# A change to a kernel

A Trainium2 kernel in raw Bass. Each change is traced through the code before it is run; then its result is given, and at the end why.

## The kernel

This version passes the check below. Parts that the changes do not touch are left out, as marked.

~~~python
from contextlib import ExitStack
import numpy as np
import concourse.bass as bass
from concourse import mybir
P = 128
ALU = mybir.AluOpType
ACT = mybir.ActivationFunctionType
AX_X = mybir.AxisListType.X
F32 = mybir.dt.float32
F32R = mybir.dt.float32r
BF16 = mybir.dt.bfloat16
U32 = mybir.dt.uint32
GRAY = (0.2989, 0.587, 0.114)
EPS = 1e-5
MASKED = -3.0e38
CAP_FACTOR = 1.25
NOWHERE = 1 << 20
def vit_tower_kernel(
    nc: bass.Bass,
    x: bass.AP,
    scharr: bass.AP,
    Wq: bass.AP,
# ... lines 23 to 31 left out
):
    B, CH, S, D = x.shape
    E, _, F = W1.shape
    DC, SC, FC = D // P, S // P, F // P
    T = B * S
    CAP = int(CAP_FACTOR * T / E)
    TAPS = 3
    REACH = P + 2
    SPAN = P + 4
    PAD_COLS = D + TAPS - 1
    ROW = D + 2
    SLOTS = [(i, min(P, CAP - i)) for i in range(0, CAP, P)]
    NS = len(SLOTS)
    SCALE = float(D) ** -0.5
    assert D == 2 * P and S == 2 * P and CH == 3 and F % P == 0
    dispatched = nc.dram_tensor("dispatched", [E * CAP, ROW], F32, kind="Internal").ap()
    out_rows = out.rearrange("b s d -> (b s) d")
    with ExitStack() as ctx:
        def sb(name, shape, dt=F32):
            return ctx.enter_context(nc.sbuf_tensor(name, shape, dt))
        def sem(name):
            return ctx.enter_context(nc.semaphore(name))
        bank = [ctx.enter_context(nc.psum_tensor(f"bank{i}", [P, 512], F32)) for i in range(8)]
        BIAS_OUT = 64
# ... lines 56 to 59 left out
        TAP_COLS = 2 * TAPS * TAPS
# ... lines 61 to 65 left out
        minus_half = sb("minus_half", [P, 4])
# ... lines 67 to 78 left out
        VG, XG, VCOLS = D, D + E, D + 2 * E + 2
        side = sb("side", [P, DC, VCOLS - D])
        const_gate = sb("const_gate", [P, E])
        WCOLS = DC * F + FC * D
        PIECE = WCOLS // 4
# ... lines 84 to 88 left out
        def halves(start, *dims):
            n = int(np.prod(dims))
            names = "abc"[:len(dims)]
            cut = f"p ({' '.join(names)}) -> p {' '.join(names)}"
            sizes = dict(zip(names, dims))
            return [t[:, start:start + n].rearrange(cut, **sizes) for t in (attn_hi, attn_lo)]
# ... lines 95 to 98 left out
        GRAY_AT = 3 * DC * S + DC * (D + VCOLS)
# ... lines 100 to 102 left out
        BAND = TAPS * 2 * SPAN
# ... lines 104 to 106 left out
        PIX, MASK, EIN = 2 * CH * SC * D, TAPS * SPAN, E * NS * ROW
# ... lines 108 to 112 left out
        red = sb("red", [P, 2, SC, D])
        tokens_mem = sb("tokens_mem", [P, max(12 * D, 4 * NS * D)])
        edges_abs = tokens_mem[:, 0:4 * D].rearrange("p (c f s) -> p c f s", c=DC, f=2)
        xT = sb("xT", [P, 2, DC, S])
# ... lines 117 to 139 left out
        TR = 3
# ... lines 141 to 156 left out
        slot = sb("slot", [P, TR, SC], U32)
        ein = images[:, 0:EIN].rearrange("p (e j r) -> p e j r", e=E, j=NS)
        einT_hi = sb("einT_hi", [P, 2, DC, CAP], F32R)
        einT_lo = sb("einT_lo", [P, 2, DC, CAP], F32R)
        def hidden_halves(n):
            if n >= FC * (E - 1) + 2:
                c = slice((n % FC) * CAP, (n % FC + 1) * CAP)
                return w_hi[:, E % 2, c], w_lo[:, E % 2, c]
            return h_hi[:, n % 3, :], h_lo[:, n % 3, :]
        h_hi = sb("h_hi", [P, 3, CAP], F32R)
        h_lo = sb("h_lo", [P, 3, CAP], F32R)
        sums = sb("sums", [P, DC, CAP])
        slot_index = tokens_mem[:, 8 * D:8 * D + CAP]
        placed = sb("placed", [P, SC])
        def pick(b, s):
            return sums[:, s, :] if b == B - 1 else tokens_mem[:, s * CAP:(s + 1) * CAP]
        SUM_BANKS, TURNED, LAST_BANKS = (4, 5), ((2, 0), (2, D), (6, 0)), (3, 7, 4)
        y = tokens_mem[:, 0:2 * NS * D].rearrange("p (b j d) -> p b j d", b=2, j=NS)
        ystats = sb("ystats", [P, NS, 6])
        ymv = sb("ymv", [P, NS, 2])
        yve = sb("yve", [P, NS])
        ynmean = sb("ynmean", [P, NS])
        yrstd = sb("yrstd", [P, 2, NS])
        ynmr = sb("ynmr", [P, 2, NS])
        z = tokens_mem[:, 2 * NS * D:4 * NS * D].rearrange("p (b j d) -> p b j d", b=2, j=NS)
        taps_in = sem("taps_in")
        wr_in = sem("wr_in")
        mean_done = sem("mean_done")
        pick_ready = sem("pick_ready")
        early_turned = sem("early_turned")
        blue_ready = sem("blue_ready")
        warm_ready = sem("warm_ready")
        wr_centred = sem("wr_centred")
        gate_in_ready = sem("gate_in_ready")
        tallied = sem("tallied")
        row_ready = sem("row_ready")
        taps_spread = sem("taps_spread")
        scaled_ready = sem("scaled_ready")
        part_ready = sem("part_ready")
        bias_in = sem("bias_in")
        consts_in = sem("consts_in")
        attn_w_in = sem("attn_w_in")
        wv_in = sem("wv_in")
        still_ready = sem("still_ready")
        w_in = [sem(f"w_in{i}") for i in range(2)]
        pix_in = [sem(f"pix_in{i}") for i in range(2)]
        first_pix = sem("first_pix")
        blanked = sem("blanked")
        rows_out = [sem(f"rows_out{i}") for i in range(TR)]
        lone_out = [sem(f"lone_out{i}") for i in range(2)]
        ein_in = [sem(f"ein_in{i}") for i in range(E)]
        z_out = [sem(f"z_out{i}") for i in range(2)]
        pool_const = sem("pool_const")
        pool_step = sem("pool_step")
# ... lines 211 to 267 left out
        yrstd_ready = sem("yrstd_ready")
        z_ready = sem("z_ready")
        block = ctx.enter_context(nc.Block())
        dispatched_w = dispatched.rearrange("(k p) r -> p k r", p=P)
        BLANKS = 4
        KB = E * CAP // P // BLANKS
        L = B - 1
        @block.sync
        def _(sp):
            def load_picture(b):
                if b >= 2:
                    sp.wait_ge(gray_ready, b - 1)
                sp.dma_start(pix[:, b % 2].rearrange("p c s d -> p (c s) d"),
                             x[b].rearrange("c (s p) d -> p (c s) d", p=P)).then_inc(pix_in[b % 2], 16)
            def load_first(e):
                if e >= 2:
                    sp.wait_ge(w_lo_ready, 4 * (e - 1))
                sp.dma_start(w_raw[:, e % 2, 0:DC * F].rearrange("p (c f) -> p c f", c=DC),
                             W1[e].rearrange("(c p) f -> p c f", p=P)).then_inc(w_in[e % 2], 16)
            def load_second(e):
                sp.dma_start(w_raw[:, e % 2, DC * F:WCOLS].rearrange("p (c d) -> p c d", c=FC),
                             W2[e].rearrange("(c p) d -> p c d", p=P)).then_inc(w_in[e % 2], 16)
            def store_lone(b):
                sp.wait_ge(lone_ready, b + 1)
                sp.dma_start(out_rows[b * S:(b + 1) * S].rearrange("(s p) d -> p s d", p=P), lone[:, b % 2]
                             ).then_inc(lone_out[b % 2], 16)
            def load_rows(e):
                full = CAP // P
                sp.dma_start(ein[:, e, 0:full, :],
                             dispatched[e * CAP:e * CAP + full * P].rearrange("(j p) r -> p j r", p=P)
                             ).then_inc(ein_in[e], 16)
                sp.dma_start(ein[0:CAP - full * P, e, full, :],
                             dispatched[e * CAP + full * P:(e + 1) * CAP]).then_inc(ein_in[e], 16)
            def fill_table(k):
                sp.dma_start(dispatched_w[:, k * KB:(k + 1) * KB, :],
                             blank[:, :].unsqueeze(1).broadcast_to([P, KB, ROW])).then_inc(blanked, 16)
# ... lines 304 to 340 left out
            for i in range(2):
                sp.wait_ge(lone_out[i], 16 * (B // 2))
                sp.wait_ge(z_out[i], 16 * NS * (E // 2))
        @block.gpsimd
        def _(pool):
            steps = [0]
            def step(ins):
                steps[0] += 1
                ins.then_inc(pool_step, 1)
            def settle():
                pool.wait_ge(pool_step, steps[0])
            def link(ins):
                step(ins)
                settle()
# ... lines 355 to 384 left out
            settle()
            pool.memset(minus_half[:, 0:4], -0.5).then_inc(pool_const, 1)
            def scale_rows(b):
                pool.wait_ge(var_ready, b + 1)
                if b >= 2:
                    pool.wait_ge(t_ready, SC * (b - 1))
                    pool.wait_ge(lexp_ready, b - 1)
                link(pool.tensor_tensor(rstd[:, b % 2], ve[:, :], minus_half[:, 0:SC], ALU.pow))
                pool.tensor_tensor(nmr[:, b % 2], nmean[:, :], rstd[:, b % 2], ALU.mult).then_inc(rstd_ready, 1)
            def number_rows(b):
                if b >= TR:
                    pool.wait_ge(rows_out[b % TR], 16 * SC * (b // TR))
                step(pool.tensor_copy(trow[:, b % TR, :, D + 1:D + 2].bitcast(U32),
                                      token_id[:, SC * b:SC * b + SC].unsqueeze(2)))
            def scale_lone(b):
                link(pool.tensor_tensor(v2[:, :], rstd[:, b % 2], rstd[:, b % 2], ALU.mult))
                link(pool.tensor_tensor(v2n[:, :], v2[:, :], mv[:, :, 1], ALU.mult))
                link(pool.tensor_scalar(v2e[:, :], v2n[:, :], 1.0, EPS / 4, ALU.mult, ALU.add))
                if b >= 2:
                    pool.wait_ge(lone_ready, b - 1)
                pool.tensor_tensor(lone_scale[:, b % 2], v2e[:, :], minus_half[:, 0:SC], ALU.pow
                                   ).then_inc(lone_scale_ready, 1)
            def gate_tokens(b):
                pool.wait_ge(rowc_ready, b + 1)
                if b >= 2:
                    pool.wait_ge(onehot_ready, b - 1)
                pool.tensor_tensor(gate_in[:, b % 2], val[:, b % 2, :, XG:XG + E],
                                   const_gate[:, :].unsqueeze(1).broadcast_to([P, SC, E]), ALU.add
                                   ).then_inc(gate_in_ready, 1)
            def tally(b):
                pool.wait_ge(onehot_ready, b + 1)
                if b >= 1:
                    pool.wait_ge(tallied, b)
                link(pool.tensor_tensor(onehots[:, b + 1, :], onehots[:, b, :], onehot[:, b % 2, 0, :], ALU.add))
                pool.tensor_tensor(onehots[:, b + 1, :], onehots[:, b + 1, :], onehot[:, b % 2, 1, :], ALU.add
                                   ).then_inc(tallied, 1)
            def scatter(b):
                pool.wait_ge(slot_ready, b + 1)
                pool.wait_ge(factor_ready, b + 1)
                settle()
                if b == 0:
                    pool.wait_ge(blanked, 16 * BLANKS)
                if b == L - 1:
                    pool.wait_ge(ein_in[0], 32)
                for s in range(SC):
                    pool.indirect_dma_start(
                        dispatched, bass.IndirectOffsetOnAxis(ap=slot[:, b % TR, s:s + 1], axis=0),
                        trow[:, b % TR, s, :], None, bounds_check=E * CAP - 1, oob_is_err=False
                    ).then_inc(rows_out[b % TR], 16)
            def add_blue(b):
                pool.wait_ge(blue_ready, b - 1)
                pool.wait_ge(warm_ready, b - 1)
                pool.tensor_tensor(red[:, b % 2], red[:, b % 2], pix[:, b % 2, 2], ALU.add).then_inc(gray_ready, 1)
# ... lines 438 to 455 left out
            def scale_out(e):
                pool.wait_ge(yvar_ready, e + 1)
                if e >= 2:
                    pool.wait_ge(z_ready, e - 1)
                link(pool.tensor_tensor(yrstd[:, e % 2], yve[:, :], minus_half[:, 0:NS], ALU.pow))
                pool.tensor_tensor(ynmr[:, e % 2], ynmean[:, :], yrstd[:, e % 2], ALU.mult).then_inc(yrstd_ready, 1)
            def scatter_tile(e, j):
                n = SLOTS[j][1]
                pool.indirect_dma_start(
                    out_rows, bass.IndirectOffsetOnAxis(ap=ein[0:n, e, j, D + 1:D + 2].bitcast(U32), axis=0),
                    z[0:n, e % 2, j, :], None, bounds_check=T - 1, oob_is_err=False
                ).then_inc(z_out[e % 2], 16)
            def scatter_out(e):
                if e == 0:
                    for i in range(2):
                        pool.wait_ge(lone_out[i], 16 * (B // 2))
                pool.wait_ge(z_ready, e + 1)
                for j in range(NS):
                    scatter_tile(e, j)
            for e in range(E - 1):
                scale_out(e)
                if e < E - 2:
                    scatter_out(e)
            def scale_last(j):
                e, c = E - 1, slice(j, j + 1)
                pool.wait_ge(yvar_ready, E + j)
                link(pool.tensor_tensor(yrstd[:, e % 2, c], yve[:, c], minus_half[:, c], ALU.pow))
                pool.tensor_tensor(ynmr[:, e % 2, c], ynmean[:, c], yrstd[:, e % 2, c], ALU.mult
                                   ).then_inc(yrstd_ready, 1)
            scale_last(0)
            scatter_out(E - 2)
            for j in range(NS):
                if j + 1 < NS:
                    scale_last(j + 1)
                pool.wait_ge(z_ready, E + j)
                scatter_tile(E - 1, j)
        @block.scalar
        def _(act):
            def scale_blue(b):
                act.wait_ge(pix_in[b % 2], 16 * (b // 2 + 1))
                act.activation(pix[:, b % 2, 2], pix[:, b % 2, 2], ACT.Copy, scale=GRAY[2] / GRAY[0]
                               ).then_inc(blue_ready, 1)
            def gray_high(b):
                act.wait_ge(gray_ready, b + 1)
                if b >= 2:
                    act.wait_ge(conv_done, DC * (b - 1))
                act.activation(gray_hi[:, b % 2, :, 1:D + 1], red[:, b % 2], ACT.Copy).then_inc(gray_hi_ready, 1)
            def band_high():
                act.wait_ge(band_ready, 2)
                act.activation(band_hi[:, :, :, :], band[:, :, :, :], ACT.Copy).then_inc(band_hi_ready, 1)
            def edges(b, c):
                if b >= 1:
                    act.wait_ge(xT_ready, b)
                act.wait_ge(conv_done, DC * b + c + 1)
                act.activation(edges_abs[:, c].rearrange("p f s -> p (f s)"), bank[c][:, :], ACT.Abs
                               ).then_inc(edges_ready, 1)
            def tokens_high(b):
                act.wait_ge(xT_ready, b + 1)
                if b >= 2:
                    act.wait_ge(scores_done, b - 1)
                act.activation(xT_hi[:, b % 2], xT[:, b % 2], ACT.Copy).then_inc(xT_hi_ready, 1)
            def project_keys(b):
                act.wait_ge(y_done, b + 1)
                if b >= 1:
                    act.wait_ge(scores_done, b)
                for c in range(DC):
                    ins = act.activation(yT_hi[:, c, :], bank[3][:, c * S:(c + 1) * S], ACT.Identity,
                                         bias=key_bias[:, c:c + 1])
                ins.then_inc(yT_hi_ready, 1)
            def project_values(b):
                act.wait_ge(v_done, b + 1)
                if b >= 2:
                    act.wait_ge(attn_done, b - 1)
                    act.wait_ge(gate_in_ready, b - 1)
                for s in range(SC):
                    act.activation(val[:, b % 2, s, :], bank[s][:, 0:VCOLS - 2], ACT.Copy)
            def row_constant(b):
                if b >= 1:
                    act.wait_ge(nbias_ready, SC * b)
                for s in range(SC):
                    ins = act.activation(rowc[:, s:s + 1], bank[s][:, VCOLS - 2:VCOLS - 1], ACT.Identity,
                                         bias=bias_dot[:, 0:1], scale=SCALE)
                ins.then_inc(rowc_ready, 1)
            def probs(b):
                if b >= 1:
                    act.wait_ge(pT_done, b)
                for s in range(SC):
                    n = (s + 1) * P
                    act.wait_ge(nbias_ready, SC * b + s + 1)
                    ins = act.activation(prob[:, s, 0:n], score[:, s, 0:n], ACT.Exp, bias=nbias[:, s:s + 1],
                                         scale=-1.0, accum_out=psumr[:, b % 2, s:s + 1])
                ins.then_inc(probs_ready, 1)
            def prob_t(b):
                act.wait_ge(pT_done, b + 1)
                if b >= 1:
                    act.wait_ge(attn_done, b)
                act.activation(probT[:, :], bank[7][:, 0:S + P], ACT.Copy).then_inc(probT_ready, 1)
            def norm_rows(b):
                act.wait_ge(rstd_ready, b + 1)
                if b >= TR:
                    act.wait_ge(rows_out[b % TR], 16 * SC * (b // TR))
                for s in range(SC):
                    act.activation(trow[:, b % TR, s, 0:D], resid[:, b % 2, s, :], ACT.Identity,
                                   bias=nmr[:, b % 2, s:s + 1], scale=rstd[:, b % 2, s:s + 1]).then_inc(t_ready, 1)
            def norm_lone(b):
                act.wait_ge(lone_scale_ready, b + 1)
                act.wait_ge(t_ready, SC * (b + 1))
                if b >= 2:
                    act.wait_ge(lone_out[b % 2], 16 * (b // 2))
                for s in range(SC):
                    ins = act.activation(lone[:, b % 2, s, :], trow[:, b % TR, s, 0:D], ACT.Copy,
                                         scale=lone_scale[:, b % 2, s:s + 1])
                ins.then_inc(lone_ready, 1)
            def route_exp(b):
                act.wait_ge(lsub_ready, b + 1)
                if b >= 1:
                    act.wait_ge(factor_ready, b)
                for s in range(SC):
                    ins = act.activation(lexp[:, s, :], lsub[:, s, :], ACT.Exp, scale=rstd[:, b % 2, s:s + 1],
                                         accum_out=lsum[:, s:s + 1])
                ins.then_inc(lexp_ready, 1)
            def split_high(n):
                e, k = divmod(n, 4)
                c = slice(k * PIECE, (k + 1) * PIECE)
                act.wait_ge(w_in[e % 2], 32 * (e // 2 + 1))
                if e >= 2:
                    act.wait_ge(h_used, FC * (e - 1))
                act.activation(w_hi[:, e % 2, c], w_raw[:, e % 2, c], ACT.Copy).then_inc(w_hi_ready, 1)
# ... lines 584 to 588 left out
            for dx in range(TAPS):
                for f in range(2):
                    tap = f * TAPS * TAPS + dx
                    ins = act.activation(band[:, dx, f, :], tap_mask[:, 0], ACT.Copy, scale=half_taps[:, tap:tap + 1])
                ins.then_inc(part_ready, 1)
            band_high()
# ... lines 595 to 604 left out
            for i in range(B):
# ... lines 606 to 610 left out
                if i + 2 < B:
                    scale_blue(i + 2)
                else:
                    split_high(i + 2 - B)
                if i >= 2:
# ... lines 616 to 633 left out
            def ein_t(e):
                if e >= 2:
                    act.wait_ge(h_done, FC * (e - 1))
                for c, b in enumerate((3, 7) if e else (0, 1)):
                    act.wait_ge(einT_done, DC * e + c + 1)
                    act.activation(einT_hi[:, e % 2, c, :], bank[b][:, 0:CAP], ACT.Copy).then_inc(einT_hi_ready, 1)
            def hidden(e, j):
                n = FC * e + j
                act.wait_ge(h_done, n + 1)
                if n >= 3:
                    act.wait_ge(h_used, min(n - 2, FC * (E - 1)))
                act.activation(hidden_halves(n)[0], bank[n % 2][:, 0:CAP], ACT.Relu).then_inc(h_hi_ready, 1)
            def store_sums(e):
                if e >= 1:
                    act.wait_ge(turned, e)
                for c in range(DC):
                    if c < DC - 1:
                        act.wait_ge(chunk_done, (DC - 1) * e + c + 1)
                    else:
                        act.wait_ge(h_used, FC * (e + 1))
                    act.activation(sums[:, c, :], bank[SUM_BANKS[c]][:, 0:CAP], ACT.Copy).then_inc(sum_ready, 1)
            def norm_out(e):
                act.wait_ge(yrstd_ready, e + 1)
                if e >= 2:
                    act.wait_ge(z_out[e % 2], 16 * NS * (e // 2))
                for j, (_, n) in enumerate(SLOTS):
                    ins = act.activation(z[0:n, e % 2, j, :], y[0:n, e % 2, j, :], ACT.Identity,
                                         bias=ynmr[0:n, e % 2, j:j + 1], scale=yrstd[0:n, e % 2, j:j + 1])
                ins.then_inc(z_ready, 1)
            ein_t(0)
            for e in range(E):
                for j in range(FC):
                    hidden(e, j)
                    if j == 0:
                        split_high(4 * e + 3)
                    if e >= 1 and j == 1:
                        store_sums(e - 1)
                    if e >= 2 and j == 2:
                        norm_out(e - 2)
                    if e == E - 1 and j == 7:
                        norm_out(e - 1)
                    if e + 1 < E:
                        if j in (3, 4, 7):
                            split_high(4 * (e + 1) + (3, 4, 7).index(j))
                        if j == 5:
                            ein_t(e + 1)
            e = E - 1
            act.wait_ge(z_out[e % 2], 16 * NS * (e // 2))
            for j, (_, n) in enumerate(SLOTS):
                act.wait_ge(yrstd_ready, E + j)
                act.activation(z[0:n, e % 2, j, :], y[0:n, e % 2, j, :], ACT.Identity,
                               bias=ynmr[0:n, e % 2, j:j + 1], scale=yrstd[0:n, e % 2, j:j + 1]
                               ).then_inc(z_ready, 1)
        @block.vector
        def _(dve):
            steps = [0]
            def step(ins):
                steps[0] += 1
                ins.then_inc(dve_step, 1)
            def settle():
                dve.wait_ge(dve_step, steps[0])
            def link(ins):
                step(ins)
                settle()
            def make_gray(b):
                dve.wait_ge(pix_in[b % 2], 16 * (b // 2 + 1))
                link(dve.scalar_tensor_tensor(red[:, b % 2], pix[:, b % 2, 1], GRAY[1] / GRAY[0], pix[:, b % 2, 0],
                                              ALU.mult, ALU.add))
                dve.scalar_tensor_tensor(red[:, b % 2], pix[:, b % 2, 2], GRAY[2] / GRAY[0], red[:, b % 2],
                                         ALU.mult, ALU.add).then_inc(gray_ready, 1)
            def red_and_green(b):
                dve.wait_ge(pix_in[b % 2], 16 * (b // 2 + 1))
                dve.scalar_tensor_tensor(red[:, b % 2], pix[:, b % 2, 1], GRAY[1] / GRAY[0], pix[:, b % 2, 0],
                                         ALU.mult, ALU.add).then_inc(warm_ready, 1)
            def gray_low(b):
                dve.wait_ge(gray_hi_ready, b + 1)
                dve.tensor_tensor(gray_lo[:, b % 2, :, 1:D + 1], red[:, b % 2],
                                  gray_hi[:, b % 2, :, 1:D + 1].bitcast(F32), ALU.subtract).then_inc(gray_lo_ready, 1)
            def make_band(dx):
                dve.wait_ge(part_ready, dx + 1)
                for dy in range(1, TAPS):
                    for f in range(2):
                        tap = (f * TAPS + dy) * TAPS + dx
                        ins = dve.scalar_tensor_tensor(band[:, dx, f, :], tap_mask[:, dy], half_taps[:, tap:tap + 1],
                                                       band[:, dx, f, :], ALU.mult, ALU.add)
                        if dx < TAPS - 1 or dy < TAPS - 1:
                            step(ins)
                        else:
                            ins.then_inc(band_ready, 1)
                    if dy < TAPS - 1:
                        settle()
            dve.memset(one_row[:, :], 1.0).then_inc(row_ready, 1)
            dve.memset(xT_hi[:, 0].bitcast(F32), 1.0).then_inc(still_ready, 1)
            dve.wait_ge(taps_spread, 1)
            dve.tensor_scalar(half_taps[:, :], bank[4][:, 0:TAP_COLS], 0.5 * GRAY[0], None, ALU.mult).then_inc(scaled_ready, 1)
            dve.wait_ge(mask_ready, TAPS)
            dve.wait_ge(scaled_ready, 1)
# ... lines 731 to 733 left out
            dve.wait_ge(first_pix, 16)
            link(dve.scalar_tensor_tensor(red[:, 0, 0], pix[:, 0, 1, 0], GRAY[1] / GRAY[0], pix[:, 0, 0, 0],
                                          ALU.mult, ALU.add))
            step(dve.scalar_tensor_tensor(red[:, 0, 0], pix[:, 0, 2, 0], GRAY[2] / GRAY[0], red[:, 0, 0],
                                          ALU.mult, ALU.add))
            dve.wait_ge(pix_in[0], 16)
            link(dve.scalar_tensor_tensor(red[:, 0, 1], pix[:, 0, 1, 1], GRAY[1] / GRAY[0], pix[:, 0, 0, 1],
                                          ALU.mult, ALU.add))
            dve.scalar_tensor_tensor(red[:, 0, 1], pix[:, 0, 2, 1], GRAY[2] / GRAY[0], red[:, 0, 1],
                                     ALU.mult, ALU.add).then_inc(gray_ready, 1)
            gray_low(0)
            dve.wait_ge(band_hi_ready, 1)
            dve.tensor_tensor(band_lo[:, :, :, :], band[:, :, :, :], band_hi[:, :, :, :].bitcast(F32), ALU.subtract
                              ).then_inc(band_lo_ready, 1)
            def tokens(b):
                dve.wait_ge(edges_ready, DC * (b + 1))
                if b >= 2:
                    dve.wait_ge(scores_done, b - 1)
                dve.tensor_tensor(xT[:, b % 2], edges_abs[:, :, 0, :], edges_abs[:, :, 1, :], ALU.add
                                  ).then_inc(xT_ready, 1)
            def tokens_low(b):
                dve.wait_ge(xT_hi_ready, b + 1)
                dve.tensor_tensor(xT_lo[:, b % 2], xT[:, b % 2], xT_hi[:, b % 2].bitcast(F32), ALU.subtract
                                  ).then_inc(xT_lo_ready, 1)
            def split_low(n):
                e, k = divmod(n, 4)
                c = slice(k * PIECE, (k + 1) * PIECE)
                dve.wait_ge(w_hi_ready, n + 1)
                dve.tensor_tensor(w_lo[:, e % 2, c], w_raw[:, e % 2, c], w_hi[:, e % 2, c].bitcast(F32),
                                  ALU.subtract).then_inc(w_lo_ready, 1)
            def residual_in(b, s):
                if s == 0:
                    dve.wait_ge(xnat_done, b + 1)
                if b == 0 and s == 0:
                    dve.wait_ge(consts_in, 48)
                ins = dve.tensor_tensor(xb[:, b % 2, s, :], bank[2][:, s * D:(s + 1) * D], bvb[:, :], ALU.add)
                step(ins) if s < SC - 1 else ins.then_inc(xb_ready, 1)
            def keys_low(b):
                dve.wait_ge(yT_hi_ready, b + 1)
                for c in range(DC):
                    ins = dve.scalar_tensor_tensor(yT_lo[:, c, :], bank[3][:, c * S:(c + 1) * S],
                                                   key_bias[:, c:c + 1], yT_hi[:, c, :].bitcast(F32),
                                                   ALU.add, ALU.subtract)
                    if c < DC - 1:
                        step(ins)
                ins.then_inc(yT_ready, 1)
            def softmax_max(b):
# ... lines 781 to 789 left out
                for s in range(SC):
                    dve.wait_ge(nmax_ready, SC * b + s + 1)
                    dve.tensor_scalar(nbias[:, s:s + 1], nmax[:, s:s + 1], rowc[:, s:s + 1], rowc[:, s:s + 1],
                                      ALU.subtract, ALU.add).then_inc(nbias_ready, 1)
            def softmax_sum(b):
                dve.wait_ge(probs_ready, b + 1)
                step(dve.reciprocal(rinv[:, b % 2, :], psumr[:, b % 2, :]))
            def residual(b):
                dve.wait_ge(attn_done, b + 1)
                settle()
                dve.wait_ge(xb_ready, b + 1)
                if b >= 2:
                    dve.wait_ge(t_ready, SC * (b - 1))
                for s, at in enumerate((7, 5)):
                    dve.scalar_tensor_tensor(resid[:, b % 2, s, :], bank[at][:, 0:D],
                                             rinv[:, b % 2, s:s + 1], xb[:, b % 2, s, :], ALU.mult, ALU.add
                                             ).then_inc(resid_ready, 1)
            def moments(b):
                for s in range(SC):
                    dve.wait_ge(resid_ready, SC * b + s + 1)
                    step(dve.bn_stats(stats[:, s, :], resid[:, b % 2, s, :]))
                if b >= 1:
                    dve.wait_ge(lone_scale_ready, b)
                settle()
                for s in range(SC):
                    step(dve.bn_aggr(mv[:, s, :], stats[:, s, :]))
                settle()
                step(dve.tensor_scalar(nmean[:, :], mv[:, :, 0], -1.0, None, ALU.mult))
                dve.tensor_scalar(ve[:, :], mv[:, :, 1], EPS, None, ALU.add).then_inc(var_ready, 1)
            def route(b):
                dve.wait_ge(attn_done, b + 1)
# ... lines 821 to 829 left out
                if b >= 1:
                    dve.wait_ge(lexp_ready, b)
                dve.tensor_tensor(lsub[:, :, :], gate[:, :, :], peak, ALU.subtract).then_inc(lsub_ready, 1)
                settle()
                link(dve.tensor_tensor(hrank[:, :, :], hit[:, :, :], rank[:, :, :], ALU.mult))
# ... lines 835 to 840 left out
            def factor(b):
                dve.wait_ge(lexp_ready, b + 1)
                dve.reciprocal(trow[:, b % TR, :, D], lsum[:, :]).then_inc(factor_ready, 1)
# ... lines 844 to 891 left out
            dve.tensor_tensor(wvT_lo[:, :, D:VCOLS], side[:, :, :], wvT_hi[:, :, D:VCOLS].bitcast(F32),
                              ALU.subtract).then_inc(setup_ev, 1)
            dve.wait_ge(pool_const, 3)
            for i in range(B):
# ... lines 896 to 926 left out
            def ein_t(e):
                for c, b in enumerate((3, 7) if e else (0, 1)):
                    dve.wait_ge(einT_hi_ready, DC * e + c + 1)
                    ins = dve.tensor_tensor(einT_lo[:, e % 2, c, :], bank[b][:, 0:CAP],
                                            einT_hi[:, e % 2, c, :].bitcast(F32), ALU.subtract)
                    ins.then_inc(einT_ready, 1)
            def hidden(e, j):
                n = FC * e + j
                dve.wait_ge(h_hi_ready, n + 1)
                hi, lo = hidden_halves(n)
                dve.scalar_tensor_tensor(lo, bank[n % 2][:, 0:CAP], 0.0, hi.bitcast(F32), ALU.max, ALU.subtract
                                         ).then_inc(h_ready, 1)
            def expert_out(e):
                if e >= 2:
                    dve.wait_ge(z_ready, e - 1)
                dve.wait_ge(turned, e + 1)
                if e == 0:
                    dve.wait_ge(ein_in[0], 64)
                for j, (_, n) in enumerate(SLOTS):
                    at, o = TURNED[j]
                    dve.scalar_tensor_tensor(y[0:n, e % 2, j, :], bank[at][0:n, o:o + D],
                                             ein[0:n, e, j, D:D + 1], ein[0:n, e, j, 0:D],
                                             ALU.mult, ALU.add).then_inc(y_ready, 1)
            def expert_stats(e):
                for j, (_, n) in enumerate(SLOTS):
                    dve.wait_ge(y_ready, NS * e + j + 1)
                    step(dve.bn_stats(ystats[0:n, j, :], y[0:n, e % 2, j, :]))
            def expert_var(e):
                if e >= 1:
                    dve.wait_ge(yrstd_ready, e)
                settle()
                for j, (_, n) in enumerate(SLOTS):
                    step(dve.bn_aggr(ymv[0:n, j, :], ystats[0:n, j, :]))
                settle()
                step(dve.tensor_scalar(ynmean[:, :], ymv[:, :, 0], -1.0, None, ALU.mult))
                settle()
                dve.tensor_scalar(yve[:, :], ymv[:, :, 1], EPS, None, ALU.add).then_inc(yvar_ready, 1)
            ein_t(0)
            for e in range(E):
                for j in range(FC):
                    hidden(e, j)
                    if j in (0, 1):
                        split_low(4 * e + 2 + j)
                    if e >= 1:
                        if j == 3:
                            expert_out(e - 1)
                        if j == (7 if e < E - 1 else 4):
                            expert_stats(e - 1)
                        if j == (7 if e < E - 1 else 5):
                            expert_var(e - 1)
                    if e + 1 < E:
                        if j in (4, 6):
                            split_low(4 * (e + 1) + (j - 4) // 2)
                        if j == 5:
                            ein_t(e + 1)
            e = E - 1
            dve.wait_ge(yrstd_ready, e)
            for j, (_, n) in enumerate(SLOTS):
                dve.wait_ge(last_done, j + 1)
                dve.scalar_tensor_tensor(y[0:n, e % 2, j, :], bank[LAST_BANKS[j]][0:n, 0:D],
                                         ein[0:n, e, j, D:D + 1], ein[0:n, e, j, 0:D],
                                         ALU.mult, ALU.add).then_inc(y_ready, 1)
                dve.wait_ge(y_ready, NS * e + j + 1)
                link(dve.bn_stats(ystats[0:n, j, :], y[0:n, e % 2, j, :]))
                link(dve.bn_aggr(ymv[0:n, j, :], ystats[0:n, j, :]))
                step(dve.tensor_scalar(ynmean[:, j:j + 1], ymv[:, j, 0:1], -1.0, None, ALU.mult))
                dve.tensor_scalar(yve[:, j:j + 1], ymv[:, j, 1:2], EPS, None, ALU.add).then_inc(yvar_ready, 1)
                settle()
        @block.tensor
        def _(pe):
            def product(to, a, b, first, last):
                (ah, al), (bh, bl) = a, b
                pe.matmul(to, ah, bh, start=first, stop=False)
                pe.matmul(to, ah, bl, start=False, stop=False)
                return pe.matmul(to, al, bh, start=False, stop=last)
            def setup_keys():
                pe.wait_ge(attn_w_in, 16 * 2)
                for c in range(DC):
                    for k in range(DC):
                        ins = pe.matmul(bank[3][:, c * D:(c + 1) * D], wq[:, k, c * P:(c + 1) * P],
                                        wk[:, k, :], start=(k == 0), stop=(k == DC - 1))
                ins.then_inc(setup_mm, 1)
            def setup_biases():
                pe.wait_ge(bias_in, 16 * 2)
                pe.wait_ge(scaled_ready, 1)
                for c in range(DC):
                    for k in range(DC):
                        pe.matmul(bank[4][:, c:c + 1], wk[:, k, c * P:(c + 1) * P], bqc[:, k:k + 1],
                                  start=(k == 0), stop=(k == DC - 1))
                for c in range(DC):
                    for k in range(DC):
                        pe.matmul(bank[4][:, DC + c:DC + c + 1], wq[:, k, c * P:(c + 1) * P], bkc[:, k:k + 1],
# ... lines 1019 to 1023 left out
            def setup_values():
                pe.wait_ge(pool_const, 1)
                pe.wait_ge(wv_in, 16)
                for c in range(DC):
                    for k in range(DC):
                        ins = pe.transpose(bank[2][:, c * D + k * P:c * D + (k + 1) * P],
                                           wv[:, k, c * P:(c + 1) * P], ident[:, :])
                ins.then_inc(setup_mm, 1)
                pe.wait_ge(wr_in, 16)
                for k in range(DC):
                    ins = pe.matmul(bank[5][:, 0:E], avg[:, :], wr[:, k, :], start=(k == 0), stop=(k == DC - 1))
                ins.then_inc(mean_done, 1)
# ... lines 1036 to 1048 left out
            def convolve(b, c, terms=range(3)):
# ... lines 1050 to 1055 left out
                for t in terms:
# ... lines 1057 to 1059 left out
                    for dx in range(TAPS):
                        if b == 0 and c == 0 and dx == 0 and t != 1:
                            pe.wait_ge(band_hi_ready if t == 0 else band_lo_ready, 1)
                        for s in range(SC):
                            first, last = t == dx == s == 0, t == dx == TAPS - 1 and s == SC - 1
# ... lines 1065 to 1070 left out
            def project_keys(b):
                pe.wait_ge(xT_hi_ready, b + 1)
                if b >= 1:
                    pe.wait_ge(yT_ready, b)
                for t, (half, of_x) in enumerate(((wqk_hi, xT_hi), (wqk_lo, xT_hi), (wqk_hi, xT_lo))):
                    if t == 2:
                        pe.wait_ge(xT_lo_ready, b + 1)
# ... lines 1078 to 1083 left out
            def tokens_as_rows(b):
                pe.wait_ge(xT_ready, b + 1)
                if b >= 1:
                    pe.wait_ge(xb_ready, b)
                for s in range(SC):
                    for c in range(DC):
                        ins = pe.transpose(bank[2][:, s * D + c * P:s * D + (c + 1) * P],
                                           xT[:, b % 2, c, s * P:(s + 1) * P], ident[:, :])
                ins.then_inc(xnat_done, 1)
            def project_values(b):
                if b == 0:
                    pe.wait_ge(setup_ev, 2)
                pe.wait_ge(edges_ready, DC * (b + 1))
                for s in range(SC):
                    t = slice(s * P, (s + 1) * P)
                    for k in range(DC):
                        ins = product(bank[s][:, 0:VCOLS], (xT_hi[:, b % 2, k, t], xT_lo[:, b % 2, k, t]),
                                      (wvT_hi[:, k, :], wvT_lo[:, k, :]), k == 0, k == DC - 1)
                ins.then_inc(v_done, 1)
# ... lines 1103 to 1116 left out
            def prob_t(b):
                pe.wait_ge(probs_ready, b + 1)
                if b >= 1:
                    pe.wait_ge(resid_ready, SC * b)
                    pe.wait_ge(onehot_ready, b)
                pe.transpose(bank[7][:, 0:P], prob[:, 0, 0:P], ident[:, :])
                pe.transpose(bank[7][:, P:2 * P], prob[:, 1, 0:P], ident[:, :])
                pe.transpose(bank[7][:, 2 * P:3 * P], prob[:, 1, P:2 * P], ident[:, :]).then_inc(pT_done, 1)
            def attend(b):
                pe.wait_ge(probT_ready, b + 1)
                pe.matmul(bank[7][:, 0:XG], probT[:, 0:P], val[:, b % 2, 0, 0:XG], start=True, stop=True)
                pe.matmul(bank[5][:, 0:XG], probT[:, P:2 * P], val[:, b % 2, 0, 0:XG], start=True, stop=False)
                pe.matmul(bank[5][:, 0:XG], probT[:, 2 * P:3 * P], val[:, b % 2, 1, 0:XG], start=False, stop=True
                          ).then_inc(attn_done, 1)
            def count(b):
                pe.wait_ge(onehot_ready, b + 1)
                if b >= 1:
                    pe.wait_ge(tallied, b)
                    pe.wait_ge(slot_ready, b)
                o, acc = 0, bank[4]
                pe.matmul(acc[:, o:o + E], ones[:, :], onehots[:, b, :], start=True, stop=False)
                pe.matmul(acc[:, o:o + E], tri[:, :], onehot[:, b % 2, 0, :], start=False, stop=True)
                pe.matmul(acc[:, o + E:o + 2 * E], ones[:, :], onehots[:, b, :], start=True, stop=False)
                pe.matmul(acc[:, o + E:o + 2 * E], ones[:, :], onehot[:, b % 2, 0, :], start=False, stop=False)
                pe.matmul(acc[:, o + E:o + 2 * E], tri[:, :], onehot[:, b % 2, 1, :], start=False, stop=True
                          ).then_inc(count_done, 1)
            def keep_warm(n):
                for _ in range(n):
                    pe.matmul(bank[3][:, :], xT_hi[:, 0, 0, 0:P], xT_hi[:, 0].rearrange("p c s -> p (c s)"),
                              start=True, stop=True)
# ... lines 1147 to 1175 left out
            def place(b):
                if b == L - 1:
                    pe.wait_ge(rowc_ready, B)
                for c in range(DC):
                    for s in range(SC):
                        pe.wait_ge(pick_ready, SC * (b - L + 1) + s + 1)
                        pe.wait_ge(t_ready, SC * b + s + 1)
                        ins = pe.matmul(bank[c][:, 0:CAP], trow[:, b % TR, s, c * P:(c + 1) * P], pick(b, s),
                                        start=(b == L - 1 and s == 0), stop=(b == L and s == SC - 1),
                                        skip_group_check=True)
                    if b == L:
                        ins.then_inc(einT_done, 1)
            def early_turn():
                pe.wait_ge(ein_in[0], 32)
                for c in range(DC):
                    for j, (o, n) in enumerate(SLOTS):
                        ins = pe.matmul(bank[c][:, o:o + n], ein[0:n, 0, j, c * P:(c + 1) * P], ident[0:n, 0:n],
                                        start=False, stop=False, skip_group_check=True)
                ins.then_inc(early_turned, 1)
# ... lines 1195 to 1198 left out
            def ein_t(e):
                pe.wait_ge(ein_in[e], 32)
                pe.wait_ge(einT_ready, DC * e)
                for c, b in enumerate((3, 7)):
                    for j, (o, n) in enumerate(SLOTS):
                        ins = pe.transpose(bank[b][:, o:o + n], ein[0:n, e, j, c * P:(c + 1) * P],
                                           ident[0:n, 0:n])
                    ins.then_inc(einT_done, 1)
# ... lines 1207 to 1219 left out
            def wait_hidden(e, j):
                pe.wait_ge(h_ready, FC * e + j + 1)
                if j % 4 == 0:
                    pe.wait_ge(w_lo_ready, 4 * e + 3 + j // 4)
            def halves_of_hidden(n, cols):
                return [half[:, cols] for half in hidden_halves(n)]
            def halves_of_second(e, first, end):
                return w_hi[:, e % 2, first:end], w_lo[:, e % 2, first:end]
            def expert_out(e, j):
                n = FC * e + j
                wait_hidden(e, j)
                w = DC * F + j * D
                for c in range(DC):
                    if j == 0 and e >= 1:
                        pe.wait_ge(sum_ready, DC * (e - 1) + c + 1)
                    ins = product(bank[SUM_BANKS[c]][:, 0:CAP], halves_of_second(e, w + c * P, w + (c + 1) * P),
                                  halves_of_hidden(n, slice(0, CAP)), j == 0, j == FC - 1)
                    if j == FC - 1 and c < DC - 1:
                        ins.then_inc(chunk_done, 1)
                ins.then_inc(h_used, 1)
            def turn_out(e):
                pe.wait_ge(sum_ready, DC * (e + 1))
                if e >= 1:
                    pe.wait_ge(y_ready, NS * e)
                for i, (o, m) in enumerate(SLOTS):
                    to, at = TURNED[i]
                    for c in range(DC):
                        ins = pe.transpose(bank[to][0:m, at + c * P:at + (c + 1) * P], sums[:, c, o:o + m],
                                           ident[:, :])
                ins.then_inc(turned, 1)
            def last_tile(i, j):
                o, m = SLOTS[i]
                w = DC * F + j * D
                ins = product(bank[LAST_BANKS[i]][0:m, 0:D], halves_of_hidden(FC * (E - 1) + j, slice(o, o + m)),
                              halves_of_second(E - 1, w, w + D), j == 0, j == FC - 1)
                if j == FC - 1:
                    ins.then_inc(last_done, 1)
# ... lines 1257 to 1276 left out
_INS = ['x', 'L0_tok_scharr', 'L0_attn_Wq', 'L0_attn_bq', 'L0_attn_Wk', 'L0_attn_bk', 'L0_attn_Wv', 'L0_attn_bv',
        'L0_ffn_Wr', 'L0_ffn_W1', 'L0_ffn_W2']
_OUTS = [((8, 256, 256), 'float32')]
def kernel(**inputs):
# ... lines 1281 to 1286 left out
    for name in _INS:
        a = _np.ascontiguousarray(inputs[name])
        arrays[f"in_{name}_dram"] = a
        args.append(nc.dram_tensor(f"in_{name}_dram", a.shape, _mybir.dt.from_np(a.dtype), kind="ExternalInput").ap())
    for i, (shape, dtype) in enumerate(_OUTS):
        dt = _mybir.dt.from_np(_np.dtype(dtype))
        args.append(nc.dram_tensor(f"out_{i}_dram", shape, dt, kind="ExternalOutput").ap())
# ... lines 1294 to 1298 left out
~~~

## The check

Each version is built for the chip and then run in the instruction-level simulator with its race detector on. The run must end, and the outputs must be finite and agree with the reference within bounds. A version can fail by a data race, a semaphore race, a deadlock, NaN or inf, wrong values, a read of memory that it has not written, or a refusal by the build. The simulator fills memory that was never written with NaN and refuses most reads of bytes that still belong to an earlier tile.

## Change 1, to the kernel above

~~~diff
--- before.py
+++ after.py
@@ -182,6 +182,7 @@
         taps_in = sem("taps_in")
         wr_in = sem("wr_in")
         mean_done = sem("mean_done")
+        last_z_ready = sem("last_z_ready")
         pick_ready = sem("pick_ready")
         early_turned = sem("early_turned")
         blue_ready = sem("blue_ready")
@@ -479,16 +480,22 @@
             def scale_last(j):
                 e, c = E - 1, slice(j, j + 1)
                 pool.wait_ge(yvar_ready, E + j)
-                link(pool.tensor_tensor(yrstd[:, e % 2, c], yve[:, c], minus_half[:, c], ALU.pow))
-                pool.tensor_tensor(ynmr[:, e % 2, c], ynmean[:, c], yrstd[:, e % 2, c], ALU.mult
-                                   ).then_inc(yrstd_ready, 1)
+                pool.tensor_tensor(yrstd[:, e % 2, c], yve[:, c], minus_half[:, c], ALU.pow).then_inc(yrstd_ready, 1)
+            def scatter_late(n):
+                if n < NS:
+                    pool.wait_ge(z_ready, E - 1 + n)
+                else:
+                    pool.wait_ge(last_z_ready, n - NS + 1)
+                scatter_tile(E - 2 + n // NS, n % NS)
+            scatter_late(0)
+            scatter_late(1)
             scale_last(0)
-            scatter_out(E - 2)
-            for j in range(NS):
-                if j + 1 < NS:
-                    scale_last(j + 1)
-                pool.wait_ge(z_ready, E + j)
-                scatter_tile(E - 1, j)
+            scatter_late(2)
+            scatter_late(3)
+            scale_last(1)
+            scatter_late(4)
+            scale_last(2)
+            scatter_late(5)
         @block.scalar
         def _(act):
             def scale_blue(b):
@@ -659,7 +666,8 @@
                 for j, (_, n) in enumerate(SLOTS):
                     ins = act.activation(z[0:n, e % 2, j, :], y[0:n, e % 2, j, :], ACT.Identity,
                                          bias=ynmr[0:n, e % 2, j:j + 1], scale=yrstd[0:n, e % 2, j:j + 1])
-                ins.then_inc(z_ready, 1)
+                    if e == E - 2 or j == NS - 1:
+                        ins.then_inc(z_ready, 1)
             ein_t(0)
             for e in range(E):
                 for j in range(FC):
@@ -677,13 +685,6 @@
                             split_high(4 * (e + 1) + (3, 4, 7).index(j))
                         if j == 5:
                             ein_t(e + 1)
-            e = E - 1
-            act.wait_ge(z_out[e % 2], 16 * NS * (e // 2))
-            for j, (_, n) in enumerate(SLOTS):
-                act.wait_ge(yrstd_ready, E + j)
-                act.activation(z[0:n, e % 2, j, :], y[0:n, e % 2, j, :], ACT.Identity,
-                               bias=ynmr[0:n, e % 2, j:j + 1], scale=yrstd[0:n, e % 2, j:j + 1]
-                               ).then_inc(z_ready, 1)
         @block.vector
         def _(dve):
             steps = [0]
@@ -970,9 +971,9 @@
                     if e >= 1:
                         if j == 3:
                             expert_out(e - 1)
+                        if j == (7 if e < E - 1 else 3):
+                            expert_stats(e - 1)
                         if j == (7 if e < E - 1 else 4):
-                            expert_stats(e - 1)
-                        if j == (7 if e < E - 1 else 5):
                             expert_var(e - 1)
                     if e + 1 < E:
                         if j in (4, 6):
@@ -981,6 +982,7 @@
                             ein_t(e + 1)
             e = E - 1
             dve.wait_ge(yrstd_ready, e)
+            dve.wait_ge(z_out[e % 2], 16 * NS * (e // 2))
             for j, (_, n) in enumerate(SLOTS):
                 dve.wait_ge(last_done, j + 1)
                 dve.scalar_tensor_tensor(y[0:n, e % 2, j, :], bank[LAST_BANKS[j]][0:n, 0:D],
@@ -989,9 +991,10 @@
                 dve.wait_ge(y_ready, NS * e + j + 1)
                 link(dve.bn_stats(ystats[0:n, j, :], y[0:n, e % 2, j, :]))
                 link(dve.bn_aggr(ymv[0:n, j, :], ystats[0:n, j, :]))
-                step(dve.tensor_scalar(ynmean[:, j:j + 1], ymv[:, j, 0:1], -1.0, None, ALU.mult))
                 dve.tensor_scalar(yve[:, j:j + 1], ymv[:, j, 1:2], EPS, None, ALU.add).then_inc(yvar_ready, 1)
-                settle()
+                dve.wait_ge(yrstd_ready, E + j)
+                dve.tensor_scalar(z[0:n, e % 2, j, :], y[0:n, e % 2, j, :], ymv[0:n, j, 0:1],
+                                  yrstd[0:n, e % 2, j:j + 1], ALU.subtract, ALU.mult).then_inc(last_z_ready, 1)
         @block.tensor
         def _(pe):
             def product(to, a, b, first, last):
~~~

### Trace

1. Hunks in diff order.
- One new semaphore, `last_z_ready`.
- Pool: `scale_last(j)` keeps only the `pow` into `yrstd[:, e % 2, c]`, which now carries `yrstd_ready`. The `ynmr` product and its `link` go. The last 2*NS scatters are issued by `scatter_late(n)`, interleaved with `scale_last`.
- ACT `norm_out`: `z_ready` is incremented once per tile for `e == E - 2`, and otherwise once per expert.
- ACT: the final block goes, with its waits on `z_out` and `yrstd_ready`.
- DVE: `expert_stats(E-2)` moves from j = 4 to j = 3, and `expert_var(E-2)` from j = 5 to j = 4.
- DVE: a new wait on `z_out[e % 2]` before the last loop.
- DVE last loop: the `ynmean` op and trailing `settle()` go. A wait on `yrstd_ready` and a `tensor_scalar` into `z` with `last_z_ready` come in.

2. Sizes. `TURNED` and `LAST_BANKS` have three entries, so NS = 3. T = 2048, and three slots mean CAP lies in 257..384, which fits E = 8 with CAP = 320 and n = 128, 128, 64. E = 8 is used below. The literal sequence `scatter_late(0)` to `scatter_late(5)` needs exactly 2*NS = 6 tiles, which holds.

3. `z_ready` counts. `norm_out(0)` to `norm_out(5)` give one each, at j == 2, total 6. `norm_out(6)` gives three, so the values are 7, 8, 9. `scatter_late(0)` waits for E-1+0 = 7, `scatter_late(1)` for 8, `scatter_late(2)` for 9. The tile index is `scatter_tile(6 + n // 3, n % 3)`: (6,0), (6,1), (6,2), (7,0), (7,1), (7,2). Do older readers see an altered count? `scatter_out(5)` waits for 6, `scale_out(6)` for 5, DVE `expert_out(6)` for 5. All lie below the range that changed. ACT is a strict FIFO by the Trainium skill's PSUM page, and each increment sits on its tile's activation.

4. `yrstd_ready` counts. `scale_out(0..6)` gives 7, then `scale_last(j)` gives 8, 9, 10. DVE waits for E + j = 8, 9, 10. `yvar_ready` is 7 after `expert_var(6)`, then 8, 9, 10, and `scale_last(j)` waits for E + j. Both match.

5. Can the new cycle between Pool and DVE lock? At j = 0 DVE posts `yvar_ready` 8 and waits for `yrstd_ready` 8. Pool first issues (6,0) and (6,1), which need ACT's `norm_out(6)` at j == 7. That call needs `yrstd_ready` 7 and `z_out[0]` ≥ 16*3*3 = 144, met by the scatters for e = 0, 2, 4 that Pool issued earlier. No part of it needs the DVE last loop. Pool then runs `scale_last(0)`, and DVE writes z and posts `last_z_ready` 1. Pool passes (6,2), issues (7,0) on `last_z_ready` 1, then waits for `yvar_ready` 9, which DVE posts without any further Pool action. j = 1 gives `yrstd_ready` 9 and `last_z_ready` 2, then (7,1). j = 2 gives 10 and 3, then (7,2). Each wait has its producer earlier in the chain.

6. Can the new DVE wait on `z_out[1]` ≥ 144 stall? It needs the scatters for e = 1, 3, 5, nine DMAs of 16. `scatter_out(5)` waits for `z_ready` 6, from `norm_out(5)` at expert 7, j == 2, ahead of the DVE tail. The next increments of `z_out[1]` come from (7,0), behind `last_z_ready` 1 and so behind this wait. No later increment can satisfy it, and 144 is every increment so far. This meets the DMA page's warning that only the full count shows that all DMAs sharing a semaphore have finished.

7. Writes to `z[:, 1]`. Earlier ACT writes come from `norm_out(5)`, earlier readers are the e = 5 scatter DMAs. The DMAs were issued after `z_ready` 6, and DVE waits for their completion, so both are ordered before the new write. `y[:, 1]` is read by `norm_out(5)` before DVE overwrites it, and the same wait covers that. ACT may still read `y[:, 0]` and write `z[:, 0]` in `norm_out(6)` while DVE works on half 1, at disjoint addresses in `tokens_mem`.

8. Is anything read too early by the new `tensor_scalar`? `y[0:n, 1, j]` is complete because DVE waited on `y_ready` 21 + j + 1. `ymv[0:n, j, 0:1]` comes from `bn_aggr` under `link`, so it has completed. That meets the VectorE page's warning that a scalar statistic read back on the same engine can be stale with no semaphore between. `yrstd[0:n, 1, j]` is Pool's `pow`, which carries the awaited increment itself. The value is (y − mean) * rstd, equal to rstd*y + (−mean*rstd). The removed `ynmean` and `ynmr` have no reader left here.

9. Legality: y and z lie in SBUF from partition 0, and the scalars are `[n,1]` F32 of one dtype, which the scalar-operand rule allows. Two AP scalars in `tensor_scalar` already appear in `softmax_max`. The `pow` operands are `[P,1]` SBUF slices; `minus_half` has four columns and c reaches only 2. At j = 2 `yve[:, 2:3]` covers partitions 64 to 127 of `ymv`, beyond the `bn_aggr` rows. Any clearing of those bytes is left out. The read set is the one already present before the change, and z uses only 0:n, so no new byte is read.

10. The removed `settle()` after each j. Iteration j + 1 writes other columns of `y`, `ystats`, `ymv`, `yve` and `z`, so the z op of tile j may still be running. `yve[:, j]` is completed before Pool's `pow` through `yvar_ready`. The step counter no longer counts the `ynmean` op, and `settle()` uses the current Python count, so the values still agree. The remaining `link` calls count only `bn_stats` and `bn_aggr`.

11. Reuse by Pool of `yrstd[:, 1, c]`. Its last readers are `norm_out(5)` and the product in `scale_out(5)`. Pool waited for `z_ready` 6 in `scatter_out(5)`, and `norm_out(5)` itself waited for `yrstd_ready` 6, which that product carries. Both are finished. `yve` is rewritten by DVE only after `yrstd_ready` 7, so after `scale_out(6)` read it.

12. The earlier statistics. At e = 7, j = 3, DVE runs `expert_out(6)`, then `expert_stats(6)`, whose waits for `y_ready` 19 to 21 are met by the ops just issued. `ystats` was last read by the `bn_aggr` calls of `expert_var(5)`, which were settled. At j = 4 `expert_var(6)` waits for `yrstd_ready` 6 from `scale_out(5)`, which needs `yvar_ready` 6 and `z_ready` 4, both from the past. `scale_out(6)` then overwrites `yrstd[:, 0]` after `z_ready` 5, so after `norm_out(4)`. The PE placement of `turn_out(6)` is left out, but the DVE wait on `turned` stays at j = 3.

13. The end. The sync engine waits for 16*3*4 = 192 on each `z_out`. Experts 0, 2, 4, 6 and 1, 3, 5, 7 give twelve scatters each. Nothing printed still expects `z_ready` above 9. One more semaphore is small against the 256 on the core, of which some are reserved, though the left-out declarations prevent an exact total.

14. Weighing: no fault was found. The riskiest new access is the DVE write of `z[:, 1]`, closed by `dve.wait_ge(z_out[e % 2], 16 * NS * (e // 2))`. The per-tile `z_ready` counting is next and agrees at 7, 8, 9. The forecast is a pass, with residual doubt in the left-out lines.

Verdict before the run: it passes the check (chance of passing: 90 in 100).

### Result

The version passed the check. It also gave the right result on a Trainium2 chip.

## Why change 1 passed

A near version failed with a semaphore race:

~~~text
SemaphoreRace: DVE (I-2362) increments semaphore 200:z_ready from 9 to 10 and is not ordered after Pool (I-562)'s wait for it >= 9, which can be met by Activation (I-1332) (incremented it to 9) and also by this update: on hardware the wait may pass after either.
~~~

From that version to this one:

~~~diff
--- before.py
+++ after.py
@@ -183,4 +183,5 @@
         wr_in = sem("wr_in")
         mean_done = sem("mean_done")
+        last_z_ready = sem("last_z_ready")
         pick_ready = sem("pick_ready")
         early_turned = sem("early_turned")
@@ -482,5 +483,8 @@
                 pool.tensor_tensor(yrstd[:, e % 2, c], yve[:, c], minus_half[:, c], ALU.pow).then_inc(yrstd_ready, 1)
             def scatter_late(n):
-                pool.wait_ge(z_ready, E - 1 + n)
+                if n < NS:
+                    pool.wait_ge(z_ready, E - 1 + n)
+                else:
+                    pool.wait_ge(last_z_ready, n - NS + 1)
                 scatter_tile(E - 2 + n // NS, n % NS)
             scatter_late(0)
@@ -991,5 +995,5 @@
                 dve.wait_ge(yrstd_ready, E + j)
                 dve.tensor_scalar(z[0:n, e % 2, j, :], y[0:n, e % 2, j, :], ymv[0:n, j, 0:1],
-                                  yrstd[0:n, e % 2, j:j + 1], ALU.subtract, ALU.mult).then_inc(z_ready, 1)
+                                  yrstd[0:n, e % 2, j:j + 1], ALU.subtract, ALU.mult).then_inc(last_z_ready, 1)
         @block.tensor
         def _(pe):
~~~

The most fragile place is Pool's wait before scattering tile (6,2), `pool.wait_ge(z_ready, E - 1 + n)` with n = 2, so 9. Pool has already run `scale_last(0)`, whose `pow` raises `yrstd_ready` to 8 and releases DVE's new `tensor_scalar` into `z[:, 1]`. ACT's third activation of `norm_out(6)` and DVE's first z write are then unordered.

In the near version both engines incremented `z_ready`. The message names DVE's increment from 9 to 10, not ordered after Pool's wait for 9, which ACT's increment can also meet. Had DVE come before ACT's third tile, the count could reach 9 with `z[0:64, 0, 2]` unwritten, and Pool would scatter old bytes (not run on a chip).

Here `.then_inc(last_z_ready, 1)` and `pool.wait_ge(last_z_ready, n - NS + 1)` give DVE its own count, 1 to 3. `z_ready` is then raised by ACT alone, to 7, 8, 9 for expert 6. In the kernel before the change ACT made every `z_ready` increment, so the ambiguity could not arise. The deciding rule, that a wait must not be satisfiable by an increment from another engine that is ordered neither after the wait nor after the increments it counts, is applied to the race that the message reports. The producers come from the code.

The trace in hindsight. Steps 3 and 5 carry the deciding facts: ACT brings `z_ready` to 7, 8, 9, and DVE posts `last_z_ready` 1 to 3. The gap is that no step asks which engine could satisfy the wait for 9 once `scale_last(0)` has released DVE. Step 14 ranks the write of `z[:, 1]` first, although the near version failed at the semaphore. Step 2 takes E = 8, whose shape is not printed. Steps 9, 12 and 13 leave to omitted lines the clearing of `ymv`, the placement of `turn_out(6)` and the semaphore total; the pass settles those doubts for the check, and the chip run gave the right result.

To carry over. When a change moves part of a semaphore's increments to another engine, check for each wait whether an increment from the new engine can arrive before the intended one, and whether the waiting engine itself released it earlier.
